# A change to a kernel

A Trainium2 kernel in raw Bass. Each change is traced through the code before it is run; then its result is given, and at the end why.

## The inputs

The reference program's inputs, by name, type and shape:

~~~text
L0_attn_x: float32 [8, 256, 128]
L0_attn_Wq: float32 [128, 128]
L0_attn_bq: float32 [128]
L0_attn_Wk: float32 [128, 128]
L0_attn_bk: float32 [128]
L0_attn_Wv: float32 [128, 128]
L0_attn_bv: float32 [128]
L0_attn_Wo: float32 [128, 128]
L0_attn_bo: float32 [128]
L0_ffn_router_w: float32 [8, 128]
L0_ffn_router_bias: float32 [8]
L0_ffn_sw1: float32 [128, 256]
L0_ffn_sw3: float32 [128, 256]
L0_ffn_sw2: float32 [256, 128]
L0_ffn_ew1: float32 [8, 128, 128]
L0_ffn_ew2: float32 [8, 128, 128]
~~~

## The kernel

This version passes the check below. Parts that the changes do not touch are left out, as marked.

~~~python
from contextlib import ExitStack
import numpy as np
import concourse.bass as bass
from concourse import mybir
F32 = mybir.dt.float32
F32R = mybir.dt.float32r
ALU = mybir.AluOpType
ACT = mybir.ActivationFunctionType
AX = mybir.AxisListType
P = 128
NB, S = 8, 256
H, HD = 16, 8
TOK = NB * S
NTILE = TOK // P
GT = 512
NG = TOK // GT
TPG = GT // P
QT = S // P
NAB, NPAIR = 2, 8
HPS = 4
SPB = H // HPS
NSTEP = NB * SPB
NRING = 2
NMAX = 3
LEAD = 6
NSLOT = 4
NE = 8
PIECES = 11
NSH = 2
VW = HD + 1
ROW0 = HD * NAB
ZERO_ROW = 96
SCALE = float(np.float32(1.0) / np.sqrt(np.float32(HD)))
EPS = 1e-5
W1, W3, E1, W2, E2, RW = 0, 256, 512, 512 + NE * P, 512 + NE * P + 256, 512 + 2 * NE * P + 256
WCOLS = RW + NE
def build_layer(nc, x, w_attn, b_rows, w_ffn, out):
    ctx = ExitStack()
    with ctx:
        def sb(name, shape, dt=F32):
            return ctx.enter_context(nc.sbuf_tensor(name, shape, dt))
        def sem(name):
            return ctx.enter_context(nc.semaphore(name))
        gate_dram = nc.dram_tensor("gate_scratch", (NE, TOK), F32, kind="Internal").ap()
        wa_all = sb("wa", [P, 4 * P + 3])
        wa = wa_all[:, 0:4 * P].rearrange("p (w d) -> p w d", w=4)
        bqkv = wa_all[:, 4 * P:]
# ... lines 48 to 61 left out
        qk_parts = sb("qk_parts", [P, 2, 4 * GT], F32R)
        parts = [m.rearrange("p (i h t) -> p i h t", i=2, h=2) for m in
                 (qk_parts[:, 0, :], qk_parts[:, 1, :], wf_hi[:, 0:4 * GT], wf[:, 0:4 * GT].bitcast(F32R))]
        wf_lo = qk_parts[:, :, :].rearrange("p g t -> p (g t)")[:, 0:RW]
        qstack = sb("qstack", [P, NSLOT, NPAIR, S], F32R)
        kstack = sb("kstack", [P, NSLOT, NAB, NPAIR, S], F32R)
        v = sb("v", [P, NTILE * H // 2, 3 * VW])
        v_parts = v[:, :, :].rearrange("p n (k w) -> p n k w", k=3)
        top = sb("top", [P, QT, H])
        top_parts = sb("top_parts", [P, 2, QT, NAB, 2, NPAIR], F32R)
        top_rows = sb("top_rows", [NAB * 2 * NPAIR, 2, S], F32R)
        probs_mem = sb("probs_mem", [P, 4 * HPS * S])
        probs = probs_mem[:, :].rearrange("p (n j q) -> p n (j q)", n=4, j=HPS)
        xt = probs_mem[:, :].rearrange("p (g t) -> p g t", t=GT)
        att_raw = sb("att_raw", [P, 2, SPB // 2, S])
        rsum = sb("rsum", [P, QT * H // 2, 2])
        att = sb("att", [P, QT, P])
        att_t = sb("att_t", [P, S])
        res1 = sb("res1", [P, QT, P])
        stats1 = sb("stats1", [P, QT, 6])
# ... lines 82 to 99 left out
        gates = [kstack[:, 2 + i, :, :, :].rearrange("p a r q -> p (a r q)").rearrange("p (e t) -> p e t", e=NE).bitcast(F32)
                 for i in range(2)]
        hid_hi = qstack[:, 0, :, :].rearrange("p r q -> p (r q)").rearrange("p (n t) -> p n t", n=4)
        hid_lo = qstack[:, 1, :, :].rearrange("p r q -> p (r q)").rearrange("p (n t) -> p n t", n=4)
        ffn = probs_mem[:, :].rearrange("p (n t) -> p n t", n=8)
        act_out, hid, acc_t = ffn[:, 0:2, :], ffn[:, 2:4, :], ffn[:, 4, :]
        res2 = ffn[:, 5, :].rearrange("p (t d) -> p t d", t=TPG)
        stats2 = ffn[:, 6, 0:6 * TPG].rearrange("p (t n) -> p t n", t=TPG)
        mv2 = ffn[:, 6, 64:64 + 2 * TPG].rearrange("p (t n) -> p t n", t=TPG)
        rstd2 = ffn[:, 6, 128:128 + TPG]
        ring = [ctx.enter_context(nc.psum_tensor(f"ring{i}", [P, 512], F32)) for i in range(NRING)]
        max_bank = [ctx.enter_context(nc.psum_tensor(f"max_bank{i}", [P, 512], F32)) for i in range(NMAX)]
        pv_bank = ctx.enter_context(nc.psum_tensor("pv_bank", [P, 512], F32))
        misc_bank = [ctx.enter_context(nc.psum_tensor(f"misc_bank{i}", [P, 512], F32)) for i in range(2)]
        pro_bank = ring + [pv_bank] + misc_bank
        shared_bank = [max_bank[0:2], ring[0:2]]
        expert_bank = (ring + max_bank)[2:3] + ring[0:2] if NRING > 2 else [max_bank[2]] + ring
        x_loaded = [sem(f"x_loaded{g}") for g in range(NG)]
        wa_loaded, brow_loaded, rw_loaded, wf_loaded = (
            sem("wa_loaded"), sem("brow_loaded"), sem("rw_loaded"), sem("wf_loaded"))
        ident_set, rows_set, zero_set, earlier_set = sem("ident_set"), sem("rows_set"), sem("zero_set"), sem("earlier_set")
        v_ones_set, pv_cleared = sem("v_ones_set"), sem("pv_cleared")
        q_cleared = [sem(f"q_cleared{i}") for i in range(NSLOT)]
        k_cleared = [sem(f"k_cleared{i}") for i in range(NSLOT)]
        pro_made, pro_act, pro_dve, qk_hi_made = sem("pro_made"), sem("pro_act"), sem("pro_dve"), sem("qk_hi_made")
        ones_loaded = [sem(f"ones_loaded{i}") for i in range(NSLOT)]
        stack_loaded = [sem(f"stack_loaded{i}") for i in range(NSLOT)]
        shift_loaded = [sem(f"shift_loaded{i}") for i in range(2)]
        max_scores, max_taken, top_split = sem("max_scores"), sem("max_taken"), sem("top_split")
        scores_made, probs_made, pv_made, pv_taken = sem("scores_made"), sem("probs_made"), sem("pv_made"), sem("pv_taken")
        misc_made, misc_act, misc_dve = sem("misc_made"), sem("misc_act"), sem("misc_dve")
        dve_chain, pool_chain = sem("dve_chain"), sem("pool_chain")
        xb_made, stats_made, rstd_made, y_made, yt_hi_made = (
            sem("xb_made"), sem("stats_made"), sem("rstd_made"), sem("y_made"), sem("yt_hi_made"))
        route_dve, route_pool = sem("route_dve"), sem("route_pool")
        gate_stored, gates_loaded = (
            [sem(f"{n}{i}") for i in range(2)] for n in ("gate_stored", "gates_loaded"))
        rw_split, w_hi_made, w_split = sem("rw_split"), sem("w_hi_made"), sem("w_split")
        up_made, act_made, hid_made, hi_made, down_made = (
            sem("up_made"), sem("act_made"), sem("hid_made"), sem("hi_made"), sem("down_made"))
        lo_made = [sem("lo_made_dve"), sem("lo_made_pool")]
        acc_taken, fin_made, fin_stats, fin_rstd, fin_out = (
            sem("acc_taken"), sem("fin_made"), sem("fin_stats"), sem("fin_rstd"), sem("fin_out"))
        out_stored = sem("out_stored")
        UP0 = NSTEP
        EX0 = UP0 + NG * NSH
        NEX = NG * NE
        NHID = NG * NSH + NEX
        LAG = 3
        LAST = EX0 + NEX + LAG + 6
        HALVES = [(t, half) for t in range(-LEAD, LAST) for half in range(2)]
        jobs = {h: [] for h in HALVES}
        PRO = [(k, g) for g in range(NG) for k in ("xT", "q", "k", "v")] + [("bo", 0)]
        for g in range(1, NG):
            n = 4 * g
            PRO[n - 1], PRO[n] = PRO[n], PRO[n - 1]
        PRE = 13
        for n in range(PRE, len(PRO)):
            jobs[(n - PRE + 1) // 2 - LEAD, (n - PRE + 1) % 2].append(("project", n))
        for b in range(NB):
            jobs[SPB * b - 2, 0].append(("shift", b))
            first = SPB * (b + 1)
            when = {"norm": (1, 0), "attT": (1, 1), "wo": (2, 0), "y": (3, 0), "yT": (3, 1)}
            if b == NB - 1:
                when = {"norm": (0, 1), "attT": (1, 1), "wo": (2, 1), "y": (4, 1), "yT": (5, 1)}
            for kind, (tick, half) in when.items():
                jobs[first + tick, half].append((kind, b))
            late = b // 2 == NG - 1
            router = EX0 if late else first + 4
            jobs[router, 1].append(("router", b))
            if b % 2:
# ... lines 171 to 177 left out
        for g in range(NG):
            jobs[max(UP0 + 1, EX0 + NE * (g - 1)), 1].append(("load gates", g))
        for n in range(NG * NSH):
            jobs[UP0 + n, 0].append(("hidden", n))
        for m in range(NEX):
            jobs[EX0 + m, 0].append(("hidden", NG * NSH + m))
            jobs[EX0 + m + LAG, 1].append(("down", m))
            if m % NE == NE - 1:
                g = m // NE
                for i, kind in enumerate(("accT", "finT", "rstd2", "norm2")):
                    jobs[EX0 + m + LAG + 1 + i, 0].append((kind, g))
        jobs[UP0 + NHID, 0].append(("last parts", 0))
        def step(t):
            return 0 <= t < NSTEP
        PRO_TAKER = {"xT": "act", "q": "dve", "k": "dve", "v": "act", "bo": "dve"}
        PRO_READ = {"act": pro_act, "dve": pro_dve}
        pro_taken = {u: sum(PRO_TAKER[w[0]] == PRO_TAKER[u[0]] for w in PRO[:n + 1]) for n, u in enumerate(PRO)}
        def wait_pro(eng, u):
            eng.wait_ge(PRO_READ[PRO_TAKER[u[0]]], pro_taken[u])
        TAKER = {"shift": "act", "norm": "dve",
                 "attT": "act", "wo": "dve", "yT": "dve", "router": "act", "combT": "act"}
        MISC_READ = {"act": misc_act, "dve": misc_dve}
        uses = [u for h in HALVES for u in jobs[h] if u[0] in TAKER]
        made = {u: i + 1 for i, u in enumerate(uses)}
        taken = {u: sum(TAKER[w[0]] == TAKER[u[0]] for w in uses[:i + 1]) for i, u in enumerate(uses)}
        def heads_of(i):
            n, k = divmod(i % SPB, 2)
            return [(n, 2 * j + k) for j in range(HPS)]
        def misc_of(u):
            return misc_bank[made[u] % 2]
        def wait_taken(eng, u):
            eng.wait_ge(MISC_READ[TAKER[u[0]]], taken[u])
        def wait_parts(eng, i, g, lo):
            if lo:
                wait_pro(eng, ("qk"[i], g))
            else:
                eng.wait_ge(qk_hi_made, 2 * g + i + 1)
        def slot_loads(b):
            return 16 * (9 * (b // NSLOT + 1) + 2 * (b // NSLOT))
        def link(eng, chain, count, ins):
            count[0] += 1
            ins.then_inc(chain, 1)
            eng.wait_ge(chain, count[0])
        def hidden_parts(n):
            if n < NG * NSH:
                g, j = divmod(n, NSH)
                return sh_hi[:, j, tokens(g)], sh_lo[:, j, tokens(g)]
            return hid_hi[:, n % 4, :], hid_lo[:, n % 4, :]
        def tokens(g):
            return slice(g * GT, (g + 1) * GT)
        def tiles(g):
            return slice(g * TPG, (g + 1) * TPG)
        block = ctx.enter_context(nc.Block())
        @block.sync
        def _(sp):
            xg = x.rearrange("b (t p) d -> p (b t) d", p=P)
            outg = out.rearrange("b (t p) d -> p (b t) d", p=P)
            sp.dma_start(xs[:, tiles(0), :], xg[:, tiles(0), :]).then_inc(x_loaded[0], 16)
            for g in range(1, NG):
                sp.dma_start(xs[:, tiles(g), :], xg[:, tiles(g), :]).then_inc(x_loaded[g], 16)
            sp.dma_start(brow[:, :], b_rows.to_broadcast([P, P + NE])).then_inc(brow_loaded, 16)
            def move(dst, src):
                return sp.dma_start(dst.bitcast(F32), src.bitcast(F32))
            def ones(b):
                sp.wait_ge(rows_set, 1)
                sp.wait_ge(k_cleared[b], 1)
                for ab in range(NAB):
                    move(kstack[32 * ab:32 * ab + 2, b, ab, :, :],
                                 one_rows[:, :, :].to_broadcast([2, NPAIR, S])).then_inc(ones_loaded[b], 16)
            def stack(b):
                s, g, t0 = b % NSLOT, b // 2, (b % 2) * S
                if b < NSLOT:
                    ones(b)
                    sp.wait_ge(q_cleared[s], 1)
                else:
                    sp.wait_ge(scores_made, 4 * SPB * (b - NSLOT + 1))
                    for r in (0, 32):
                        move(qstack[r:r + 2, s, :, :], kstack[ZERO_ROW:ZERO_ROW + 2, s, 0, :, :]).then_inc(stack_loaded[s], 16)
                for i, part in enumerate((0, 0, 1)):
                    wait_parts(sp, 0, g, part)
                    r = 32 * i + ROW0
                    move(qstack[r:r + NAB * HD, s, :, :],
                         parts[g][:, 0, part, t0:t0 + S]).then_inc(stack_loaded[s], 16)
                for i, part in ((0, 0), (2, 0), (1, 1)):
                    wait_parts(sp, 1, g, part)
                    for ab in range(NAB):
                        r = 32 * i + ROW0 + HD * ab
                        move(kstack[r:r + HD, s, ab, :, :],
                             parts[g][64 * ab:64 * ab + 64, 1, part, t0:t0 + S]).then_inc(stack_loaded[s], 16)
            def load_gates(g):
                if g < 2:
                    sp.wait_ge(scores_made, 4 * NSTEP)
                else:
                    sp.wait_ge(hid_made, NG * NSH + NE * (g - 1))
                for i in range(2):
                    sp.wait_ge(gate_stored[i], 16 * (g + 1))
                src = gate_dram.rearrange("(o e) t -> o e t", o=1)[:, :, tokens(g)]
                sp.dma_start(gates[g % 2], src.to_broadcast([P, NE, GT])).then_inc(gates_loaded[g % 2], 16)
            for b in range(3):
                stack(b)
            for tick, half in HALVES:
                for kind, b in jobs[tick, half]:
                    if kind == "shift":
                        wait_taken(sp, (kind, b))
                        for ab in range(NAB):
                            move(qstack[32 * ab:32 * ab + 2, b % NSLOT, :, :],
# ... lines 284 to 286 left out
                    if kind == "combT":
                        wait_taken(sp, (kind, b))
                        sp.dma_start(gate_dram[:, b * S:(b + 1) * S], comb_t[:, b % 2, :]).then_inc(gate_stored[b % 2], 16)
                    if kind == "norm2":
                        sp.wait_ge(fin_out, b + 1)
                        sp.dma_start(outg[:, tiles(b), :], xs[:, tiles(b), :]).then_inc(out_stored, 16)
                    if kind == "load gates":
                        load_gates(b)
                if half and step(tick) and tick % SPB == 3 and tick // SPB + NSLOT < NB:
                    stack(tick // SPB + NSLOT)
                    if tick // SPB + NSLOT == NB - 1:
                        for b in (NB - 2, NB - 1):
                            sp.wait_ge(stack_loaded[b % NSLOT], slot_loads(b))
                        sp.dma_start(wf[:, :], w_ffn[:, 0:RW]).then_inc(wf_loaded, 16)
            sp.wait_ge(out_stored, 16 * NG)
        @block.gpsimd
        def _(pool):
            cnt = [0]
            def chain(ins):
                link(pool, pool_chain, cnt, ins)
            chain(pool.memset(ident[:, :], 0.0))
            pool.affine_select(out=ident[:, :], in_=ident[:, :], compare_op=ALU.not_equal, fill=1.0, base=0,
                               pattern=[[-1, P]], channel_multiplier=1).then_inc(ident_set, 1)
            pool.memset(one_rows[:, :, :].bitcast(F32), 1.0).then_inc(rows_set, 1)
            for s in (2, 3):
                pool.memset(kstack[:, s, :, :, :].bitcast(F32), 0.0).then_inc(k_cleared[s], 1)
                pool.memset(qstack[:, s, :, :].bitcast(F32), 0.0).then_inc(q_cleared[s], 1)
            pool.memset(minus_half[:, :], -0.5)
            chain(pool.memset(earlier[:, :, :], 1.0))
            pool.affine_select(out=earlier[:, :, :], in_=earlier[:, :, :], compare_op=ALU.is_gt, fill=0.0, base=0,
                               pattern=[[1, NE], [-1, NE]], channel_multiplier=0).then_inc(earlier_set, 1)
            pool.wait_ge(rw_loaded, 16)
            chain(pool.tensor_scalar(rw_parts[:, 0, :], rw[:, :], 1.0, None, ALU.mult))
            pool.tensor_tensor(rw_parts[:, 1, :], rw[:, :], rw_parts[:, 0, :].bitcast(F32), ALU.subtract).then_inc(rw_split, 1)
            wait_pro(pool, ("bo", 0))
            for g in range(NG):
                pool.tensor_tensor(xs[:, tiles(g), :], xs[:, tiles(g), :],
                                   bo_all[:, None, :].to_broadcast([P, TPG, P]), ALU.add).then_inc(xb_made, 1)
            cuts = [slice(c, c + RW // PIECES) for c in range(0, RW, RW // PIECES)]
            assert cuts[-1].stop == RW
            for tick, half in HALVES:
                piece = tick - SPB * (NSLOT + 1)
                if half and 0 <= piece < PIECES:
                    if piece == 0:
                        pool.wait_ge(wf_loaded, 16)
                        for b in range(NSLOT, NB):
                            pool.wait_ge(stack_loaded[b % NSLOT], slot_loads(b))
                    c = cuts[piece]
                    pool.tensor_scalar(wf_hi[:, c], wf[:, c], 1.0, None, ALU.mult).then_inc(w_hi_made, 1)
                if half == 0 and 0 < piece <= PIECES:
                    c = cuts[piece - 1]
                    pool.wait_ge(w_hi_made, piece)
                    pool.tensor_tensor(wf_lo[:, c], wf[:, c], wf_hi[:, c].bitcast(F32), ALU.subtract).then_inc(w_split, 1)
                for kind, n in jobs[tick, half]:
                    if kind == "wo":
# ... lines 342 to 386 left out
                    if kind == "hidden" and n % 2:
                        pool.wait_ge(hi_made, n + 1)
                        hi, lo = hidden_parts(n)
                        pool.tensor_tensor(lo, hid[:, 1, :], hi.bitcast(F32), ALU.subtract).then_inc(lo_made[1], 1)
        @block.scalar
        def _(act):
            act.dma_start(wa_all[:, :], w_attn).then_inc(wa_loaded, 16)
            act.dma_start(rw[:, :], w_ffn[:, RW:]).then_inc(rw_loaded, 16)
            def take_projection(n):
                kind, g = PRO[n]
                bank = pro_bank[n % len(pro_bank)]
                if kind == "bo":
                    return
                act.wait_ge(pro_made, n + 1)
                if kind == "xT":
                    nc.scalar.copy(xt[:, g, :], bank[:, :]).then_inc(pro_act, 1)
                elif kind == "v":
                    nc.scalar.copy(v_parts[:, g * TPG * H // 2:(g + 1) * TPG * H // 2, 0:3:2, 0:HD],
                                   bank[:, :].rearrange("p (n k d) -> p n k d", k=2, d=HD)).then_inc(pro_act, 1)
                else:
                    i = "qk".index(kind)
                    if n == 1:
                        act.wait_ge(wa_loaded, 16)
                    nc.scalar.activation(parts[g][:, i, 0, :], bank[:, :], ACT.Identity,
                                         bias=bqkv[:, i:i + 1]).then_inc(qk_hi_made, 1)
            def hi_part(n):
                m = n - NG * NSH
                act.wait_ge(hid_made, n + 1)
                if m >= 4:
                    act.wait_ge(down_made, m - 3)
                nc.scalar.copy(hidden_parts(n)[0], hid[:, n % 2, :]).then_inc(hi_made, 1)
            for n in range(PRE):
                take_projection(n)
            for tick, half in HALVES:
                for c in (2 * half, 2 * half + 1):
                    if step(tick):
                        k = 4 * tick + c
                        act.wait_ge(scores_made, k + 1)
                        if tick >= 2:
                            act.wait_ge(pv_made, tick - 1)
                        nc.scalar.activation(probs[:, k // 2 % 4, c % 2 * 512:(c % 2 + 1) * 512], ring[k % NRING][:, :],
                                             ACT.Exp, scale=SCALE).then_inc(probs_made, 1)
                    if c == 2 and step(tick - 1) and tick % 2 == 0:
                        i = tick - 1
                        act.wait_ge(pv_made, i + 1)
                        nc.scalar.copy(att_raw[:, i // SPB % 2, i % SPB // 2, :], pv_bank[:, 0:S]).then_inc(pv_taken, 1)
                for kind, b in jobs[tick, half]:
                    if TAKER.get(kind) == "act" or kind == "yT":
                        act.wait_ge(misc_made, made[kind, b])
                    if kind == "project":
                        take_projection(b)
                    if kind in TAKER:
                        misc = misc_of((kind, b))
                    if kind == "shift":
                        if b >= 2:
                            act.wait_ge(shift_loaded[b % 2], 32 * (b // 2))
                        nc.scalar.copy(top_rows[:, b % 2, :], misc[0:NAB * 2 * NPAIR, 0:S]).then_inc(misc_act, 1)
                    if kind == "attT":
                        nc.scalar.copy(att_t[:, :], misc[:, 0:S]).then_inc(misc_act, 1)
                    if kind == "yT":
                        nc.scalar.copy(yt_hi[:, b * S:(b + 1) * S], misc[:, 0:S]).then_inc(yt_hi_made, 1)
                    if kind == "router":
                        if b % 2 == 0 and b:
                            act.wait_ge(route_dve, 3 * (b // 2) - 2)
                        nc.scalar.activation(expl[:, QT * (b % 2):QT * (b % 2) + QT, :],
                                             misc[:, 0:QT * NE].rearrange("p (t e) -> p t e", e=NE), ACT.Exp,
                                             scale=-1.0).then_inc(misc_act, 1)
                    if kind == "combT":
                        if b >= 2:
                            act.wait_ge(gate_stored[b % 2], 16 * (b // 2))
                        nc.scalar.copy(comb_t[:, b % 2, :], misc[0:NE, 0:S]).then_inc(misc_act, 1)
                    if kind == "hidden":
                        act.wait_ge(up_made, b + 1)
                        if b >= 2:
                            act.wait_ge(hid_made, b - 1)
                        if b < NG * NSH:
                            nc.scalar.activation(act_out[:, b % 2, :], shared_bank[b % 2][0][:, :], ACT.Silu).then_inc(act_made, 1)
                        else:
                            nc.scalar.activation(act_out[:, b % 2, :], expert_bank[(b - NG * NSH) % 3][:, :], ACT.Gelu).then_inc(act_made, 1)
                        if b:
                            hi_part(b - 1)
                    if kind == "last parts":
                        hi_part(NHID - 1)
                    if kind == "accT":
                        act.wait_ge(down_made, NE * (b + 1))
                        if b:
                            act.wait_ge(fin_made, b)
                        nc.scalar.copy(acc_t, max_bank[b % 2][:, :]).then_inc(acc_taken, 1)
        @block.vector
        def _(dve):
            cnt = [0]
            def chain(ins):
                link(dve, dve_chain, cnt, ins)
            dve.memset(zero_col[:, :], 0.0).then_inc(zero_set, 1)
            dve.wait_ge(zero_set, 1)
            def clear(tile, n, cleared):
                dve.tensor_copy(tile, zero_col[:, :].to_broadcast([P, n])).then_inc(cleared, 1)
            def take_projection(n):
                kind, g = PRO[n]
                bank = pro_bank[n % len(pro_bank)]
                if kind in ("q", "k"):
                    i = "qk".index(kind)
                    dve.wait_ge(qk_hi_made, 2 * g + i + 1)
                    dve.scalar_tensor_tensor(out=parts[g][:, i, 1, :], in0=bank[:, :], scalar=bqkv[:, i:i + 1],
                                             in1=parts[g][:, i, 0, :].bitcast(F32), op0=ALU.add,
                                             op1=ALU.subtract).then_inc(pro_dve, 1)
                if kind == "bo":
                    dve.wait_ge(brow_loaded, 16)
                    dve.wait_ge(pro_made, n + 1)
                    dve.tensor_tensor(bo_all[:, :], bank[:, 0:P], brow[:, 0:P], ALU.add).then_inc(pro_dve, 1)
            for s in range(2):
                clear(kstack[:, s, :, :, :].rearrange("p a r q -> p (a r q)"), NAB * NPAIR * S, k_cleared[s])
                clear(qstack[:, s, :, :].rearrange("p r q -> p (r q)"), NPAIR * S, q_cleared[s])
            dve.wait_ge(wa_loaded, 16)
            for n in range(PRE):
                take_projection(n)
            dve.memset(v_parts[:, :, 0:3:2, HD:VW], 1.0).then_inc(v_ones_set, 1)
            dve.memset(v_parts[:, :, 1, :], 0.0).then_inc(v_ones_set, 1)
            for tick, half in HALVES:
                if step(tick + LEAD):
                    i = tick + LEAD
                    b, heads = i // SPB, heads_of(i)
                    if i % SPB == 0 and b and not half:
                        dve.wait_ge(top_split, b)
                    for c in range(2):
# ... lines 512 to 516 left out
                    if half and i % SPB == SPB - 1:
                        dve.wait_ge(max_taken, 4 * (i + 1))
                        if b >= 2:
                            dve.wait_ge(misc_made, made["shift", b - 2])
                        tops = top[:, :, :].rearrange("p q (a r) -> p q a r", a=NAB)
                        hi, lo = (top_parts[:, b % 2, :, :, n, :] for n in range(2))
                        chain(dve.tensor_scalar(hi, tops, -1.0, None, ALU.mult))
                        dve.scalar_tensor_tensor(out=lo, in0=tops, scalar=-1.0, in1=hi.bitcast(F32), op0=ALU.mult,
                                                 op1=ALU.subtract).then_inc(top_split, 1)
                for kind, b in jobs[tick, half]:
                    if kind in TAKER:
                        misc = misc_of((kind, b))
                    if kind == "project":
                        take_projection(b)
                        if b == len(PRO) - 1:
                            wait_pro(dve, ("v", NG - 1))
                            dve.memset(pv_bank[:, :], 0.0).then_inc(pv_cleared, 1)
                    if kind == "norm":
                        dve.wait_ge(misc_made, made[kind, b])
                        heads = misc[:, :].rearrange("p (n r) -> p n r", r=32)[:, :, 0:2 * VW].rearrange(
                            "p n (k w) -> p n k w", k=2)
                        chain(dve.reciprocal(rsum[:, :, :], heads[:, :, :, HD]))
                        dve.tensor_tensor(att[:, :, :].rearrange("p t (n k d) -> p (t n) k d", k=2, d=HD), heads[:, :, :, 0:HD],
                                          rsum[:, :, :, None].to_broadcast([P, QT * H // 2, 2, HD]),
                                          ALU.mult).then_inc(misc_dve, 1)
                    if kind == "wo":
# ... lines 543 to 561 left out
                    if kind == "yT":
                        dve.wait_ge(yt_hi_made, b + 1)
                        dve.tensor_tensor(yt_lo[:, b * S:(b + 1) * S], misc[:, 0:S],
                                          yt_hi[:, b * S:(b + 1) * S].bitcast(F32), ALU.subtract).then_inc(misc_dve, 1)
                    if kind == "sig":
                        dve.wait_ge(route_pool, 4 * b + 1)
# ... lines 568 to 576 left out
                    if kind == "hidden":
# ... lines 578 to 585 left out
                        if b % 2:
                            dve.wait_ge(hi_made, b)
                            hi, lo = hidden_parts(b - 1)
                            dve.tensor_tensor(lo, hid[:, 0, :], hi.bitcast(F32), ALU.subtract).then_inc(lo_made[0], 1)
                    if kind == "finT":
                        dve.wait_ge(fin_made, b + 1)
# ... lines 592 to 606 left out
        def _(pe):
            mm = nc.tensor.matmul
            def project(n):
                kind, g = PRO[n]
                bank = pro_bank[n % len(pro_bank)]
                if n >= len(pro_bank):
                    wait_pro(pe, PRO[n - len(pro_bank)])
                if kind == "xT":
                    pe.wait_ge(x_loaded[g], 16)
                    for t in range(TPG):
                        ins = nc.tensor.transpose(bank[:, t * P:(t + 1) * P], xs[:, g * TPG + t, :], ident[:, :])
                if kind == "q":
                    wait_pro(pe, ("xT", g))
                    pe.wait_ge(wa_loaded, 16)
                if kind in ("q", "k"):
                    ins = mm(bank[:, :], wa[:, "qk".index(kind), :], xt[:, g, :], start=True, stop=True)
                if kind == "v":
                    for t in range(TPG):
                        ins = mm(bank[:, t * P:(t + 1) * P], xt[:, g, t * P:(t + 1) * P], wa[:, 2, :], start=True, stop=True)
                if kind == "bo":
                    ins = mm(bank[:, 0:P], bqkv[:, 2:3].to_broadcast([P, P]), wa[:, 3, :], start=True, stop=True)
                ins.then_inc(pro_made, 1)
            def three(out_ap, w_hi, w_lo, m_hi, m_lo, first, last):
                mm(out_ap, w_lo, m_hi, start=first, stop=False)
                mm(out_ap, w_hi, m_lo, start=False, stop=False)
                return mm(out_ap, w_hi, m_hi, start=False, stop=last)
            def maxima(i, c):
                b, heads = i // SPB, heads_of(i)
                s = b % NSLOT
                if i % SPB == 0 and c == 0:
                    pe.wait_ge(stack_loaded[s], slot_loads(b))
                    pe.wait_ge(ones_loaded[s], 32)
                qt, n = c // 2, 4 * i + c
                if n >= NMAX:
                    pe.wait_ge(max_taken, n - NMAX + 1)
                for j in range(2):
                    ab, r = heads[2 * (c % 2) + j]
                    ins = mm(max_bank[n % NMAX][:, j * S:(j + 1) * S], qstack[:, s, r, qt * P:(qt + 1) * P],
                             kstack[:, s, ab, r, :], start=True, stop=True)
                ins.then_inc(max_scores, 1)
            def scores(i, c):
                b, heads = i // SPB, heads_of(i)
                s, k, kt = b % NSLOT, 4 * i + c, c // 2
                if i % SPB == 0 and c == 0:
                    pe.wait_ge(shift_loaded[b % 2], 32 * (b // 2 + 1))
                if k >= NRING:
                    pe.wait_ge(probs_made, k - NRING + 1)
                for j in range(2):
                    ab, r = heads[2 * (c % 2) + j]
                    ins = mm(ring[k % NRING][:, j * S:(j + 1) * S], kstack[:, s, ab, r, kt * P:(kt + 1) * P],
                             qstack[:, s, r, :], start=True, stop=True)
                ins.then_inc(scores_made, 1)
            def times_v(i, kt):
                b, (n, k) = i // SPB, divmod(i % SPB, 2)
                if kt == 0 and i == 0:
                    pe.wait_ge(v_ones_set, 2)
                    pe.wait_ge(pv_cleared, 1)
                if kt == 0 and k == 0 and i:
                    pe.wait_ge(pv_taken, i // 2)
# ... lines 666 to 676 left out
            for tick, half in HALVES:
# ... lines 678 to 684 left out
                for kind, b in jobs[tick, half]:
# ... lines 686 to 691 left out
                    if kind == "shift":
                        if b == 0:
                            wait_pro(pe, ("v", NG - 1))
                            wait_pro(pe, ("bo", 0))
                        pe.wait_ge(top_split, b + 1)
                        for t in range(QT):
# ... lines 698 to 752 left out
                    if kind == "hidden" and b >= NG * NSH:
                        m = b - NG * NSH
                        g, e = divmod(m, NE)
                        if m in (1, 2):
                            pe.wait_ge(hid_made, NG * NSH)
                        if m >= 3:
                            pe.wait_ge(act_made, b - 2)
# ... lines 760 to 762 left out
                    if kind == "down":
                        g, e = divmod(b, NE)
                        acc = max_bank[g % 2][:, :]
                        if e == 0:
                            pe.wait_ge(hid_made, NG * NSH - 1)
                            if g >= 2:
                                pe.wait_ge(acc_taken, g - 1)
# ... lines 770 to 786 left out
_ARGS = ("x", "w_attn", "b_rows", "w_ffn")
def lay_out(i):
    def by_ab_d_pair(w):
        return w.reshape(-1, NAB, NPAIR, HD).transpose(0, 1, 3, 2).reshape(w.shape)
    wq, wk = (by_ab_d_pair(np.asarray(i[f"L0_attn_W{n}"])) for n in "qk")
    biases = [by_ab_d_pair(np.asarray(i[f"L0_attn_b{n}"])[None]).T for n in "qk"] + [np.asarray(i["L0_attn_bv"])[:, None]]
    w_attn = np.concatenate([wq, wk, np.asarray(i["L0_attn_Wv"]), np.asarray(i["L0_attn_Wo"])] + biases, axis=1)
    b_rows = np.concatenate([np.asarray(i["L0_attn_bo"]), np.asarray(i["L0_ffn_router_bias"])])[None]
    rows = lambda w: np.asarray(w).transpose(1, 0, 2).reshape(P, -1)
    w_ffn = np.concatenate([np.asarray(i["L0_ffn_sw1"]), np.asarray(i["L0_ffn_sw3"]), rows(i["L0_ffn_ew1"]),
                            rows(np.asarray(i["L0_ffn_sw2"]).reshape(NSH, P, P)), rows(i["L0_ffn_ew2"]),
                            np.asarray(i["L0_ffn_router_w"]).T], axis=1)
    return dict(zip(_ARGS, (np.asarray(i["L0_attn_x"]), w_attn, b_rows, w_ffn)))
def kernel(**inputs):
    import concourse.bacc as _bacc
    from concourse.bass_utils import run_bass_kernel_spmd as _run
    nc = _bacc.Bacc("TRN2", target_bir_lowering=False, num_devices=1)
    arrays = {f"{n}_dram": np.ascontiguousarray(a) for n, a in lay_out(inputs).items()}
    args = [nc.dram_tensor(n, a.shape, mybir.dt.from_np(a.dtype), kind="ExternalInput").ap() for n, a in arrays.items()]
    args.append(nc.dram_tensor("out_dram", (NB, S, P), F32, kind="ExternalOutput").ap())
    build_layer(nc, *args)
    return _run(nc, [arrays], core_ids=[0]).results[0]["out_dram"]
~~~

## The check

Each version is built for the chip and then run in the instruction-level simulator with its race detector on. The run must end, and the outputs must be finite and agree with the reference within bounds. A version can fail by a data race, a semaphore race, a deadlock, NaN or inf, wrong values, a read of memory that it has not written, or a refusal by the build. The simulator fills memory that was never written with NaN and refuses most reads of bytes that still belong to an earlier tile.

## Change 1, to the kernel above

~~~diff
--- before.py
+++ after.py
@@ -72,7 +72,8 @@
         top_rows = sb("top_rows", [NAB * 2 * NPAIR, 2, S], F32R)
         probs_mem = sb("probs_mem", [P, 4 * HPS * S])
         probs = probs_mem[:, :].rearrange("p (n j q) -> p n (j q)", n=4, j=HPS)
-        xt = probs_mem[:, :].rearrange("p (g t) -> p g t", t=GT)
+        xt = probs_mem[:, 0:NG * GT].rearrange("p (g t) -> p g t", t=GT)
+        qk = probs_mem[:, NG * GT:].rearrange("p (g i t) -> p g i t", g=2, i=2)
         att_raw = sb("att_raw", [P, 2, SPB // 2, S])
         rsum = sb("rsum", [P, QT * H // 2, 2])
         att = sb("att", [P, QT, P])
@@ -111,7 +112,7 @@
         max_bank = [ctx.enter_context(nc.psum_tensor(f"max_bank{i}", [P, 512], F32)) for i in range(NMAX)]
         pv_bank = ctx.enter_context(nc.psum_tensor("pv_bank", [P, 512], F32))
         misc_bank = [ctx.enter_context(nc.psum_tensor(f"misc_bank{i}", [P, 512], F32)) for i in range(2)]
-        pro_bank = ring + [pv_bank] + misc_bank
+        pro_bank = ring + misc_bank
         shared_bank = [max_bank[0:2], ring[0:2]]
         expert_bank = (ring + max_bank)[2:3] + ring[0:2] if NRING > 2 else [max_bank[2]] + ring
         x_loaded = [sem(f"x_loaded{g}") for g in range(NG)]
@@ -121,7 +122,9 @@
         v_ones_set, pv_cleared = sem("v_ones_set"), sem("pv_cleared")
         q_cleared = [sem(f"q_cleared{i}") for i in range(NSLOT)]
         k_cleared = [sem(f"k_cleared{i}") for i in range(NSLOT)]
-        pro_made, pro_act, pro_dve, qk_hi_made = sem("pro_made"), sem("pro_act"), sem("pro_dve"), sem("qk_hi_made")
+        pro_made, pro_act, pro_dve = sem("pro_made"), sem("pro_act"), sem("pro_dve")
+        qk_hi_made, qk_lo_made = sem("qk_hi_made"), sem("qk_lo_made")
+        first_q_loaded = sem("first_q_loaded")
         ones_loaded = [sem(f"ones_loaded{i}") for i in range(NSLOT)]
         stack_loaded = [sem(f"stack_loaded{i}") for i in range(NSLOT)]
         shift_loaded = [sem(f"shift_loaded{i}") for i in range(2)]
@@ -149,11 +152,11 @@
         LAST = EX0 + NEX + LAG + 6
         HALVES = [(t, half) for t in range(-LEAD, LAST) for half in range(2)]
         jobs = {h: [] for h in HALVES}
-        PRO = [(k, g) for g in range(NG) for k in ("xT", "q", "k", "v")] + [("bo", 0)]
+        PRO = [(k, g) for g in range(NG) for k in ("xT", "k", "q", "v")] + [("bo", 0)]
         for g in range(1, NG):
             n = 4 * g
             PRO[n - 1], PRO[n] = PRO[n], PRO[n - 1]
-        PRE = 13
+        PRE = 9
         for n in range(PRE, len(PRO)):
             jobs[(n - PRE + 1) // 2 - LEAD, (n - PRE + 1) % 2].append(("project", n))
         for b in range(NB):
@@ -189,11 +192,14 @@
         jobs[UP0 + NHID, 0].append(("last parts", 0))
         def step(t):
             return 0 <= t < NSTEP
-        PRO_TAKER = {"xT": "act", "q": "dve", "k": "dve", "v": "act", "bo": "dve"}
+        PRO_TAKER = {(k, g): "dve" if k == "bo" or k in ("q", "k") and g < 2 else "act" for k, g in PRO}
         PRO_READ = {"act": pro_act, "dve": pro_dve}
-        pro_taken = {u: sum(PRO_TAKER[w[0]] == PRO_TAKER[u[0]] for w in PRO[:n + 1]) for n, u in enumerate(PRO)}
+        pro_taken = {u: sum(PRO_TAKER[w] == PRO_TAKER[u] for w in PRO[:n + 1]) for n, u in enumerate(PRO)}
+        hi_order = [u for u in PRO if u[0] in ("q", "k")]
         def wait_pro(eng, u):
-            eng.wait_ge(PRO_READ[PRO_TAKER[u[0]]], pro_taken[u])
+            eng.wait_ge(PRO_READ[PRO_TAKER[u]], pro_taken[u])
+        def wait_hi(eng, u):
+            eng.wait_ge(qk_hi_made, hi_order.index(u) + 1)
         TAKER = {"shift": "act", "norm": "dve",
                  "attT": "act", "wo": "dve", "yT": "dve", "router": "act", "combT": "act"}
         MISC_READ = {"act": misc_act, "dve": misc_dve}
@@ -208,12 +214,18 @@
         def wait_taken(eng, u):
             eng.wait_ge(MISC_READ[TAKER[u[0]]], taken[u])
         def wait_parts(eng, i, g, lo):
-            if lo:
-                wait_pro(eng, ("qk"[i], g))
+            u = ("qk"[i], g)
+            if not lo:
+                wait_hi(eng, u)
+            elif g < 2:
+                wait_pro(eng, u)
             else:
-                eng.wait_ge(qk_hi_made, 2 * g + i + 1)
-        def slot_loads(b):
-            return 16 * (9 * (b // NSLOT + 1) + 2 * (b // NSLOT))
+                eng.wait_ge(qk_lo_made, hi_order.index(u) - 3)
+        def wait_stack(eng, b):
+            s = b % NSLOT
+            eng.wait_ge(stack_loaded[s], 16 * (9 * (b // NSLOT + 1) + 2 * (b // NSLOT) - (3 if s == 0 else 0)))
+            if b == 0:
+                eng.wait_ge(first_q_loaded, 16 * 3)
         def link(eng, chain, count, ins):
             count[0] += 1
             ins.then_inc(chain, 1)
@@ -227,6 +239,15 @@
             return slice(g * GT, (g + 1) * GT)
         def tiles(g):
             return slice(g * TPG, (g + 1) * TPG)
+        def stack_q(eng, b):
+            g, t0 = b // 2, b % 2 * S
+            eng.wait_ge(q_cleared[b % NSLOT], 1)
+            for i, part in enumerate((0, 0, 1)):
+                wait_parts(eng, 0, g, part)
+                r = 32 * i + ROW0
+                eng.dma_start(qstack[r:r + NAB * HD, b % NSLOT, :, :].bitcast(F32),
+                              parts[g][:, 0, part, t0:t0 + S].bitcast(F32)).then_inc(
+                                  stack_loaded[b % NSLOT] if b else first_q_loaded, 16)
         block = ctx.enter_context(nc.Block())
         @block.sync
         def _(sp):
@@ -248,22 +269,18 @@
                 s, g, t0 = b % NSLOT, b // 2, (b % 2) * S
                 if b < NSLOT:
                     ones(b)
-                    sp.wait_ge(q_cleared[s], 1)
                 else:
                     sp.wait_ge(scores_made, 4 * SPB * (b - NSLOT + 1))
                     for r in (0, 32):
                         move(qstack[r:r + 2, s, :, :], kstack[ZERO_ROW:ZERO_ROW + 2, s, 0, :, :]).then_inc(stack_loaded[s], 16)
-                for i, part in enumerate((0, 0, 1)):
-                    wait_parts(sp, 0, g, part)
-                    r = 32 * i + ROW0
-                    move(qstack[r:r + NAB * HD, s, :, :],
-                         parts[g][:, 0, part, t0:t0 + S]).then_inc(stack_loaded[s], 16)
                 for i, part in ((0, 0), (2, 0), (1, 1)):
                     wait_parts(sp, 1, g, part)
                     for ab in range(NAB):
                         r = 32 * i + ROW0 + HD * ab
                         move(kstack[r:r + HD, s, ab, :, :],
                              parts[g][64 * ab:64 * ab + 64, 1, part, t0:t0 + S]).then_inc(stack_loaded[s], 16)
+                if b:
+                    stack_q(sp, b)
             def load_gates(g):
                 if g < 2:
                     sp.wait_ge(scores_made, 4 * NSTEP)
@@ -296,7 +313,7 @@
                     stack(tick // SPB + NSLOT)
                     if tick // SPB + NSLOT == NB - 1:
                         for b in (NB - 2, NB - 1):
-                            sp.wait_ge(stack_loaded[b % NSLOT], slot_loads(b))
+                            wait_stack(sp, b)
                         sp.dma_start(wf[:, :], w_ffn[:, 0:RW]).then_inc(wf_loaded, 16)
             sp.wait_ge(out_stored, 16 * NG)
         @block.gpsimd
@@ -308,9 +325,14 @@
             pool.affine_select(out=ident[:, :], in_=ident[:, :], compare_op=ALU.not_equal, fill=1.0, base=0,
                                pattern=[[-1, P]], channel_multiplier=1).then_inc(ident_set, 1)
             pool.memset(one_rows[:, :, :].bitcast(F32), 1.0).then_inc(rows_set, 1)
-            for s in (2, 3):
+            def clear(s):
                 pool.memset(kstack[:, s, :, :, :].bitcast(F32), 0.0).then_inc(k_cleared[s], 1)
                 pool.memset(qstack[:, s, :, :].bitcast(F32), 0.0).then_inc(q_cleared[s], 1)
+            clear(2)
+            stack_q(pool, 0)
+            pool.memset(v_parts[:, :, 0:3:2, HD:VW], 1.0).then_inc(v_ones_set, 1)
+            pool.memset(v_parts[:, :, 1, :], 0.0).then_inc(v_ones_set, 1)
+            clear(3)
             pool.memset(minus_half[:, :], -0.5)
             chain(pool.memset(earlier[:, :, :], 1.0))
             pool.affine_select(out=earlier[:, :, :], in_=earlier[:, :, :], compare_op=ALU.is_gt, fill=0.0, base=0,
@@ -318,6 +340,12 @@
             pool.wait_ge(rw_loaded, 16)
             chain(pool.tensor_scalar(rw_parts[:, 0, :], rw[:, :], 1.0, None, ALU.mult))
             pool.tensor_tensor(rw_parts[:, 1, :], rw[:, :], rw_parts[:, 0, :].bitcast(F32), ALU.subtract).then_inc(rw_split, 1)
+            for n, (kind, g) in enumerate(hi_order[4:]):
+                i = "qk".index(kind)
+                pool.wait_ge(qk_hi_made, n + 5)
+                wait_pro(pool, (kind, g))
+                pool.tensor_tensor(parts[g][:, i, 1, :], qk[:, g - 2, i, :], parts[g][:, i, 0, :].bitcast(F32),
+                                   ALU.subtract).then_inc(qk_lo_made, 1)
             wait_pro(pool, ("bo", 0))
             for g in range(NG):
                 pool.tensor_tensor(xs[:, tiles(g), :], xs[:, tiles(g), :],
@@ -330,7 +358,7 @@
                     if piece == 0:
                         pool.wait_ge(wf_loaded, 16)
                         for b in range(NSLOT, NB):
-                            pool.wait_ge(stack_loaded[b % NSLOT], slot_loads(b))
+                            wait_stack(pool, b)
                     c = cuts[piece]
                     pool.tensor_scalar(wf_hi[:, c], wf[:, c], 1.0, None, ALU.mult).then_inc(w_hi_made, 1)
                 if half == 0 and 0 < piece <= PIECES:
@@ -409,6 +437,9 @@
                         act.wait_ge(wa_loaded, 16)
                     nc.scalar.activation(parts[g][:, i, 0, :], bank[:, :], ACT.Identity,
                                          bias=bqkv[:, i:i + 1]).then_inc(qk_hi_made, 1)
+                    if g >= 2:
+                        nc.scalar.activation(qk[:, g - 2, i, :], bank[:, :], ACT.Identity,
+                                             bias=bqkv[:, i:i + 1]).then_inc(pro_act, 1)
             def hi_part(n):
                 m = n - NG * NSH
                 act.wait_ge(hid_made, n + 1)
@@ -424,6 +455,8 @@
                         act.wait_ge(scores_made, k + 1)
                         if tick >= 2:
                             act.wait_ge(pv_made, tick - 1)
+                        if k == 4:
+                            act.wait_ge(qk_lo_made, 4)
                         nc.scalar.activation(probs[:, k // 2 % 4, c % 2 * 512:(c % 2 + 1) * 512], ring[k % NRING][:, :],
                                              ACT.Exp, scale=SCALE).then_inc(probs_made, 1)
                     if c == 2 and step(tick - 1) and tick % 2 == 0:
@@ -484,9 +517,9 @@
             def take_projection(n):
                 kind, g = PRO[n]
                 bank = pro_bank[n % len(pro_bank)]
-                if kind in ("q", "k"):
+                if kind in ("q", "k") and g < 2:
                     i = "qk".index(kind)
-                    dve.wait_ge(qk_hi_made, 2 * g + i + 1)
+                    wait_hi(dve, (kind, g))
                     dve.scalar_tensor_tensor(out=parts[g][:, i, 1, :], in0=bank[:, :], scalar=bqkv[:, i:i + 1],
                                              in1=parts[g][:, i, 0, :].bitcast(F32), op0=ALU.add,
                                              op1=ALU.subtract).then_inc(pro_dve, 1)
@@ -497,11 +530,10 @@
             for s in range(2):
                 clear(kstack[:, s, :, :, :].rearrange("p a r q -> p (a r q)"), NAB * NPAIR * S, k_cleared[s])
                 clear(qstack[:, s, :, :].rearrange("p r q -> p (r q)"), NPAIR * S, q_cleared[s])
+            dve.memset(pv_bank[:, :], 0.0).then_inc(pv_cleared, 1)
             dve.wait_ge(wa_loaded, 16)
             for n in range(PRE):
                 take_projection(n)
-            dve.memset(v_parts[:, :, 0:3:2, HD:VW], 1.0).then_inc(v_ones_set, 1)
-            dve.memset(v_parts[:, :, 1, :], 0.0).then_inc(v_ones_set, 1)
             for tick, half in HALVES:
                 if step(tick + LEAD):
                     i = tick + LEAD
@@ -528,9 +560,6 @@
                         misc = misc_of((kind, b))
                     if kind == "project":
                         take_projection(b)
-                        if b == len(PRO) - 1:
-                            wait_pro(dve, ("v", NG - 1))
-                            dve.memset(pv_bank[:, :], 0.0).then_inc(pv_cleared, 1)
                     if kind == "norm":
                         dve.wait_ge(misc_made, made[kind, b])
                         heads = misc[:, :].rearrange("p (n r) -> p n r", r=32)[:, :, 0:2 * VW].rearrange(
@@ -615,7 +644,7 @@
                     pe.wait_ge(x_loaded[g], 16)
                     for t in range(TPG):
                         ins = nc.tensor.transpose(bank[:, t * P:(t + 1) * P], xs[:, g * TPG + t, :], ident[:, :])
-                if kind == "q":
+                if kind == "k":
                     wait_pro(pe, ("xT", g))
                     pe.wait_ge(wa_loaded, 16)
                 if kind in ("q", "k"):
@@ -634,7 +663,7 @@
                 b, heads = i // SPB, heads_of(i)
                 s = b % NSLOT
                 if i % SPB == 0 and c == 0:
-                    pe.wait_ge(stack_loaded[s], slot_loads(b))
+                    wait_stack(pe, b)
                     pe.wait_ge(ones_loaded[s], 32)
                 qt, n = c // 2, 4 * i + c
                 if n >= NMAX:
~~~

### Trace

1. Hunks in order.
- `xt` becomes columns 0:2048 of `probs_mem`; new `qk` is columns 2048:4096, [P,2,2,512].
- `pro_bank` loses `pv_bank`, leaving 4 banks.
- New semaphores `qk_lo_made`, `first_q_loaded`.
- `PRO` puts k before q; `PRE` goes 13 to 9.
- `PRO_TAKER` is keyed by unit; q/k of g>=2 go to act. `hi_order`, `wait_hi` are new.
- `wait_parts` gains a g>=2 branch; `wait_stack` replaces `slot_loads`.
- `stack_q` moves q DMAs: pool issues b=0, SP the rest, after the k loads.
- Pool: `clear(2)`, `stack_q`, the two `v` memsets, `clear(3)`, then four subtracts for lo parts.
- Act: a second activation into `qk`, and a wait at k==4.
- DVE: lo parts only for g<2; `pv_bank` memset moved early; `v` memsets removed.
- PE: the xT and `wa_loaded` waits move to "k"; maxima uses `wait_stack`.

2. Order of `PRO` after the swaps: 0 xT0, 1 k0, 2 q0, 3 xT1, 4 v0, 5 k1, 6 q1, 7 xT2, 8 v1, 9 k2, 10 q2, 11 xT3, 12 v2, 13 k3, 14 q3, 15 v3, 16 bo. Jobs: n=9 at (-6,1), n=10 at (-5,0), n=13 at (-4,1), n=15 at (-3,1), n=16 at (-2,0), the same half as shift 0 but appended earlier. Every k follows its xT, and q and v follow k on PE, so moving the xT wait to "k" covers them. Act's `if n == 1` now meets k0, the first use of the bias.

3. Taker counts. pro_act: xT0 1, xT1 2, v0 3, xT2 4, v1 5, k2 6, q2 7, xT3 8, v2 9, k3 10, q3 11, v3 12. pro_dve: k0 1, q0 2, k1 3, q1 4, bo 5. Each engine increments in this order. The `PRO_TAKER` expression binds as bo or (q/k and g<2), which agrees with the DVE test.

4. Is a PSUM bank reused before its readers finish? Banks by n%4: ring0 takes 0,4,8,12,16; ring1 1,5,9,13; misc0 2,6,10,14; misc1 3,7,11,15. n=5 waits pro_dve>=3? No: `PRO[n - len(pro_bank)]` is PRO[1]=k0, so pro_dve>=1, and DVE's read follows act's through `wait_hi`. n=9 waits k1, pro_dve>=3. n=13 waits k2, pro_act>=6; both act reads precede that increment, and the Trainium skill's PSUM page states that the ScalarE queue is strict FIFO, the increment sitting on the later read. n=16 waits v2, pro_act>=9. Shift 0 uses a misc bank and scores use the rings: PE waits v3 (pro_act>=12, past q3 on misc0) and bo (pro_dve>=5). Ordered.

5. Does `qk` collide with `probs`? `probs` slots are 1024 columns; k=0..3 write slots 0 and 1 (the `xt` half), k=4..7 slots 2 and 3 (the `qk` half). PE's last read of `xt` is v3, before its first scores, which act awaits through `scores_made`. Pool's reads of `qk` end with the fourth `qk_lo_made`; act waits for 4 at k==4, ahead of the overwrite. Act's own writes of `qk` are covered by the same wait, since Pool waits `pro_act` for them before its subtracts. Closed.

6. Are pool's subtract operands ready? k2 has `hi_order` index 4: wait qk_hi_made>=5, then pro_act>=6, the increment on the `qk` write. q3, the last: qk_hi_made>=8, pro_act>=11. All operands are in SBUF, legal for GpSimd, and shapes are [P,512]. Consumers wait index-3: k2 1, q2 2, k3 3, q3 4, matching the order of increments. The value is still (bank+bias) minus hi.

7. Load counts. Slot 0, b=0: 6 k loads, 96; formula 9-3=6, plus 48 on `first_q_loaded` for three loads. b=4 adds 2+6+3=11, total 17; formula 18+2-3=17. Slot 1: 9, then 20; formula 20. Each semaphore gets increments from one queue, and each wait asks the full total, as the skill's DMA page requires. Slot 0's next loads start only after `scores_made`>=16, past PE's wait, so they cannot fill in for b=0.

8. For b=0 SP no longer waits `q_cleared[0]`. Can the clear race with the q DMAs, the shift move or PE? Pool waits `q_cleared[0]` before issuing; PE waits `first_q_loaded` before maxima 0; SP's shift move follows `wait_taken` on a copy of a bank that PE fills after maxima. Ordered transitively. For b>=1 `stack_q` waits on SP itself.

9. Can `wf_lo` overwrite `qk_parts` while pool's DMA still reads it? Pool's piece 0 does not wait `first_q_loaded`, since b is 4..7. It waits for stack_loaded[0]=272, whose b=4 loads follow SP's wait on `scores_made`, hence PE's `first_q_loaded` wait. Closed. `wf` and `wf_hi` overwrites wait on b=6,7 and b=4..7, whose loads waited on the lo parts.

10. Deadlock? Pool's `stack_q` needs DVE's clear, q0 hi (act) and lo (pro_dve>=2), n=2 in the prologue; none needs pool beyond `ident_set`, issued earlier. SP's stack(2) needs `k_cleared[2]`, issued before pool's wait, and k1/q1, n=5,6, inside PRE. Maxima 0 needs pool's DMA, then DVE takes maxima after nine prologue entries. Pool's subtract loop needs q3 at act's (-3,0); PE reaches it through maxima of b=0 (i=0..3), loaded already. Slot 3's clear precedes the subtracts. Act's k==4 wait needs pool only up to that loop, which needs nothing from tick 1. bo needs n=12's bank, taken at (-4,0). No cycle. stack(3)'s call and PE's dispatch of prologue work lie in omitted lines.

11. `v` and `pv_bank`. Pool's memsets write w=8 of parts 0 and 2 and all of part 1; act writes w=0..7 of parts 0 and 2, disjoint bytes. PE awaits `v_ones_set`>=2. `pv_bank` is no longer touched by projections, so the early memset has no competitor, and i==0 awaits `pv_cleared`. No matmul now precedes the memset; a seed of 0 is what the skill's PSUM page calls safe whether bits are set or clear. The start flags of times_v are left out.

12. Build side: the pool DMAs keep dtype F32 on both ends and 32768 elements each side ([16,8,256] against [128,256]), so nothing is cast. Two more semaphores bring the printed total to roughly 80. SBUF does not grow. Whether omitted lines name `slot_loads` cannot be seen; all printed uses are replaced.

13. Weighing: no fault was found. The riskiest new access is act's k=4 write over `qk`, closed by `act.wait_ge(qk_lo_made, 4)`; next is the pool-issued q load of b=0, closed by `eng.wait_ge(first_q_loaded, 16 * 3)`. The forecast is a pass, with the omitted lines as the remaining doubt.

Verdict before the run: it passes the check (chance of passing: 88 in 100).

### Result

The version passed the check.

## Why change 1 passed

A near version failed with a data race:

~~~text
RaceCondition: Single-core race (core 0)
WRITE(probs_mem) without proper synchronization with prior op READ(probs_mem) which is Pool instruction #24, but this WRITE is only synchronized with Pool instructions through #10.
Prior Instruction I-308 :  PL TensorTensor wait:S[pro_act]>=7 out=[dt.float32r@wf_hi_set+512:[[2816, 128], [1, 512]]] in=[dt.float32@probs_mem_set+2048:[[4096, 128], [1, 512]], dt.float32@wf_hi_set:[[2816, 128], [1, 512]]] op=AluOpType.subtract  update:S[qk_lo_made]++1
[cut]
~~~

From that version to this one:

~~~diff
--- before.py
+++ after.py
@@ -456,4 +456,6 @@
                         if tick >= 2:
                             act.wait_ge(pv_made, tick - 1)
+                        if k == 4:
+                            act.wait_ge(qk_lo_made, 4)
                         nc.scalar.activation(probs[:, k // 2 % 4, c % 2 * 512:(c % 2 + 1) * 512], ring[k % NRING][:, :],
                                              ACT.Exp, scale=SCALE).then_inc(probs_made, 1)
~~~

The most fragile point is the reuse of `probs_mem`. `qk` occupies columns 2048 to 4095, and the Exp at k=4 writes columns 2048 to 2559, since `k // 2 % 4` is 2. Those columns hold the biased q of group 2, written by ScalarE and later read by Pool. The Exp's only other wait at k=4, `scores_made`, comes from PE (the `pv_made` wait starts at tick 2, and k=4 is in tick 1), and nothing printed makes the scores at that point depend on Pool's subtracts. Only `act.wait_ge(qk_lo_made, 4)` at `k == 4` orders them. Pool makes exactly four such increments, one per subtract, so one wait covers k=4 to 7 and every later reuse by ScalarE.

The near version lacks just that wait. Its message names the prior reader: the Pool subtract I-308, waiting `pro_act>=7`, reading `probs_mem` at offset 2048 and writing `wf_hi` at 512. That is the lo part of q in group 2. The writer is not printed; it is likely the Exp at k=4, the first whose range meets that read. It was ordered with Pool only through #10, while the read is #24.

The deciding rule comes from the message and the code: a write over bytes another engine reads needs a semaphore path from that read.

The trace in hindsight. The forecast was right. Step 5 decided it: it asked whether `qk` collides with `probs` and closed the question with the fourth `qk_lo_made`, the very line the near version lacks. Recounting gives the same values: pro_act 6, 7, 10 and 11 for k2, q2, k3 and q3, 17 loads for slot 0 and 20 for slot 1, and 272 for `stack_loaded[0]`. Steps 10 and 11 leaned partly on left-out lines, the PE dispatch and the start flags of `times_v`. The simulator's pass settles those doubts for its own run, including the absence of a deadlock; it settles nothing for the chip, which was not run.

To carry over. When a prologue buffer is laid over memory that a later phase writes, list every engine that still reads it, and check that the first overlapping write waits for the last of those reads, here Pool's fourth subtract before ScalarE's Exp.
